# Two mixture-of-experts layers around causal attention with rotary positions and LayerNorm

A Trainium2 kernel in Tile, and a series of changes to it. Each change is traced through the code, then its result is given.

The kernel works on eight sequences of 1024 tokens in groups of four 128-token tiles, and `run` calls a table of jobs slot by slot, 18 slots to a period. Dense groups send every token through all 16 experts on TensorE and scale the hidden rows by routing weights. Two sorted chunks instead scatter rows to DRAM by expert, run blocks of them with the owning expert's weights, and gather the results back. One PSUM tile is split by hand into eight banks, with `hold` and `other_bank` choosing free ones. Tile supplies the semaphores and gives each tagged tile one of its tag's buffers, while `tc.manual_schedule()` keeps the job order that the code sets.

## The inputs

The reference program's inputs, by name, type and shape:

~~~text
L0_attn_x: float32 [8, 1024, 128]
L0_attn_w_q: float32 [128, 128]
L0_attn_w_k: float32 [128, 128]
L0_attn_w_v: float32 [128, 128]
L0_ffn_input_ids: int32 [2, 64]
L0_ffn_gate_w: float32 [16, 128]
L0_ffn_gate_b: float32 [16]
L0_ffn_w13: float32 [16, 128, 128]
L0_ffn_w2: float32 [16, 128, 64]
L0_ffn_w13_s: float32 [128, 128]
L0_ffn_w2_s: float32 [128, 64]
~~~

## The kernel

This version passes the check below.

~~~python
import math
from contextlib import ExitStack
import concourse.bass as bass
import concourse.tile as tile
from concourse import mybir
from concourse.ap import dram_disjoint_views
from concourse.masks import make_causal_mask, make_identity, make_upper_triangular
from concourse._compat import with_exitstack
F32 = mybir.dt.float32
I32 = mybir.dt.int32
AF = mybir.ActivationFunctionType
ALU = mybir.AluOpType
AX = mybir.AxisListType
PSUM = bass.MemoryType.PSUM
P = 128
TOPK = 4
ROUTE_SCALE = 2.5
LN_EPS = 1e-5
TAKEN = 3.0e38
PAD = -3.0e38
MASKED = -1.0e30
@with_exitstack
def kernel_body(
    ctx: ExitStack,
    tc: tile.TileContext,
    x: bass.AP,
    w_qkv: bass.AP,
    gate_w: bass.AP,
    gate_b: bass.AP,
    w_gate: bass.AP,
    w_up: bass.AP,
    w_sh: bass.AP,
    w_down: bass.AP,
    w_sh_down: bass.AP,
    rope: bass.AP,
    w_table: bass.AP,
    out: bass.AP,
):
    nc = tc.nc
    B, S, D = x.shape
    E = gate_w.shape[1]
    I = w_sh_down.shape[0]
    NT = S // P
    GT = 4
    NG = NT // GT
    W = GT * P
    EI = E * I
    NP = EI // P
    SCALE = 1.0 / math.sqrt(D)
    assert D == P and 2 * I == P and NG == 2 and B == 8
    const = ctx.enter_context(tc.tile_pool(name="const", bufs=1))
    xpool = ctx.enter_context(tc.tile_pool(name="xpool", bufs=5))
    sort = ctx.enter_context(tc.tile_pool(name="sort", bufs=2))
    store = ctx.enter_context(tc.tile_pool(name="store", bufs=1, space=bass.MemoryType.DRAM))
    ln = ctx.enter_context(tc.tile_pool(name="ln", bufs=2))
    small = ctx.enter_context(tc.tile_pool(name="small", bufs=2))
    work = ctx.enter_context(tc.tile_pool(name="work", bufs=3))
    big = ctx.enter_context(tc.tile_pool(name="big", bufs=2))
    att = ctx.enter_context(tc.tile_pool(name="att", bufs=2))
    dram = ctx.enter_context(tc.tile_pool(name="dram", bufs=3, space=bass.MemoryType.DRAM))
    ps_all = ctx.enter_context(tc.tile_pool(name="ps_all", bufs=1, space=PSUM))
    psum = ps_all.tile([P, 8 * W], F32, name="psum")
    def bank(i, n=1):
        return psum[:, i * W : (i + n) * W]
    held = {n: set() for n in range(8)}
    by_age = [6, 7, 1, 2, 3, 4, 5]
    now = [-1]
    def other_bank():
        for n in by_age:
            free = not held[n] & {now[0] - 1, now[0], now[0] + 1} and now[0] >= 0
            if n > 5 or free:
                by_age.remove(n)
                by_age.append(n)
                return bank(n)
    def tiles_of(ap):
        return ap.rearrange("p (j q) -> p j q", q=P)
    ident = const.tile([P, P], F32, name="ident")
    make_identity(nc, ident)
    causal = const.tile([P, P], F32, name="causal")
    make_causal_mask(nc, causal, MASKED)
    neg_half = const.tile([P, GT], F32, name="neg_half")
    nc.gpsimd.memset(neg_half, -0.5)
    biased = []
    for n in range(4):
        bi = const.tile([P, GT, E + TOPK], F32, name=f"biased{n}")
        nc.gpsimd.memset(bi[:, :, E:], PAD)
        biased.append(bi)
    tri = const.tile([P, P], F32, name="tri")
    make_upper_triangular(nc, tri, 1.0, diag=False)
    ones = const.tile([P, P], F32, name="ones")
    nc.gpsimd.memset(ones, 1.0)
    CB = 2
    CT = CB * NT
    NS = CT * TOPK + E
    counts_i = const.tile([P, CT], I32, name="counts_i")
    nc.gpsimd.iota(counts_i, pattern=[[P, CT]], base=0, channel_multiplier=0)
    number_i = const.tile([P, 1], I32, name="number_i")
    nc.gpsimd.iota(number_i, pattern=[[0, 1]], base=0, channel_multiplier=1)
    counts = const.tile([P, CT], F32, name="counts")
    nc.gpsimd.tensor_copy(counts, counts_i)
    number = const.tile([P, 1], F32, name="number")
    nc.gpsimd.tensor_copy(number, number_i)
    LEAD = 8
    sums = []
    for n in range(2):
        sm = const.tile([P, LEAD + CT, E], F32, name=f"sums{n}")
        nc.gpsimd.memset(sm[:, :LEAD, :], 0.0)
        es = const.tile([P, LEAD + E], F32, name=f"esums{n}")
        nc.gpsimd.memset(es[:, :LEAD], 0.0)
        sums.append((sm, es))
    zeros = sums[0][0][:, :LEAD, :].rearrange("p t e -> p (t e)")
    ctx.enter_context(tc.manual_schedule())
    xs, mvs = [None] * B, {}
    def load_x(b, g):
        if g == 0:
            xs[b] = xpool.tile([P, NT, D], F32, tag="x", name=f"x{b}")
        tiles = slice(g * GT, (g + 1) * GT)
        nc.sync.dma_start(
            out=xs[b][:, tiles, :], in_=x[b].rearrange("(t p) d -> p t d", p=P)[:, tiles, :]
        )
    load_x(0, 0)
    SW = P // GT
    gw = const.tile([P, SW], F32, name="gw")
    nc.vector.memset(gw[:, E:], 0.0)
    nc.scalar.dma_start(out=gw[:, :E], in_=gate_w)
    gb = const.tile([P, E], F32, name="gb")
    nc.scalar.dma_start(out=gb, in_=gate_b.broadcast_to([P, E]))
    ws = const.tile([P, 2 * I], F32, name="ws")
    nc.scalar.dma_start(out=ws, in_=w_sh)
    wg = const.tile([P, EI], F32, name="wg")
    wu = const.tile([P, EI], F32, name="wu")
    for n in range(2):
        cols = slice(n * EI // 2, (n + 1) * EI // 2)
        nc.scalar.dma_start(out=wg[:, cols], in_=w_gate[:, cols])
        nc.scalar.dma_start(out=wu[:, cols], in_=w_up[:, cols])
    load_x(0, 1)
    load_x(1, 0)
    wd = const.tile([P, NP, D], F32, name="wd")
    nc.sync.dma_start(out=wd, in_=w_down.rearrange("(n p) d -> p n d", p=P))
    wsd = const.tile([P, 2, D], F32, name="wsd")
    for n in range(2):
        rows = slice(n * I, (n + 1) * I)
        nc.vector.memset(wsd[rows, 1 - n, :], 0.0)
        nc.sync.dma_start(out=wsd[rows, n, :], in_=w_sh_down)
    wqkv = const.tile([P, 3, D], F32, name="wqkv")
    cs = const.tile([P, 2, S], F32, name="cs")
    for n in range(19):
        nc.tensor.matmul(bank(2)[:, :P], ident, ident, start=True, stop=True)
    def stats(key, b, tiles):
        if key not in mvs:
            mvs[key] = small.tile([P, NT, 2], F32, tag="mv", name=f"mv_{key}", bufs=16)
        for t in tiles:
            st = small.tile([P, 6], F32, tag="st", name=f"st_{key}_{t}", bufs=3)
            nc.vector.bn_stats(st, xs[b][:, t, :])
            nc.vector.bn_aggr(mvs[key][:, t, :], st)
    def deviation(key, g):
        tiles = slice(g * GT, (g + 1) * GT)
        rstd = small.tile([P, GT], F32, tag="rstd", name=f"rs_{key}_{g}", bufs=6)
        nc.vector.tensor_scalar(rstd, mvs[key][:, tiles, 1], LN_EPS, None, ALU.add)
        nc.gpsimd.tensor_tensor(rstd, rstd, neg_half, ALU.pow)
        return rstd
    def normed(key, b, g, rstd, tag="xn", bufs=3):
        xn = ln.tile([P, GT, D], F32, tag=tag, name=f"xn_{key}_{g}", bufs=bufs)
        for j in range(GT):
            t = g * GT + j
            nc.vector.tensor_scalar(
                xn[:, j, :], xs[b][:, t, :], mvs[key][:, t, 0:1], rstd[:, j : j + 1],
                ALU.subtract, ALU.mult,
            )
        return xn
    def transposed(key, g, xn, hT):
        pt = other_bank()
        for j in range(GT):
            nc.tensor.transpose(tiles_of(pt)[:, j, :], xn[:, j, :], ident)
        nc.scalar.copy(hT, pt)
    class Group:
        chunk = None
        def __init__(self, layer, b, g, n):
            self.layer, self.b, self.g, self.n = layer, b, g, n
            self.nm = f"{layer}_{b}_{g}"
            self.key = f"f{layer}_{b}"
        def norm_a(self):
            self.rstd = deviation(self.key, self.g)
        def norm_b(self):
            self.xn = normed(self.key, self.b, self.g, self.rstd)
        def turn(self):
            self.hT = ln.tile([P, W], F32, tag="hT", name=f"hT_{self.nm}")
            transposed(self.key, self.g, self.xn, self.hT)
        def route_a(self):
            lt = other_bank()[:, :P]
            for j in range(GT):
                nc.tensor.matmul(
                    lt[j * SW : (j + 1) * SW, :], gw, self.hT[:, j * P : (j + 1) * P],
                    start=True, stop=True, tile_position=(0, j * SW),
                )
            self.lt = small.tile([P, P], F32, tag="lt", name=f"lt_{self.nm}", bufs=1)
            nc.scalar.copy(self.lt, lt)
        def route_b(self):
            self.lg = other_bank()[:, :P]
            nc.tensor.transpose(self.lg, self.lt, ident)
        def score(self):
            self.sc = small.tile([P, GT, E], F32, tag="sc", name=f"sc_{self.nm}")
            lg = self.lg.rearrange("p (j e) -> p j e", e=SW)[:, :, :E]
            nc.scalar.activation(self.sc, lg, AF.Exp, scale=-1.0)
        def top_a(self):
            nc.vector.tensor_scalar(self.sc, self.sc, 1.0, None, ALU.add)
            nc.vector.reciprocal(self.sc, self.sc)
            self.bi = biased[self.n % 2 + (2 if self.chunk else 0)]
            nc.vector.tensor_tensor(
                self.bi[:, :, :E], self.sc, gb.unsqueeze(1).broadcast_to([P, GT, E]), ALU.add
            )
            self.m8 = small.tile([P, GT, 8], F32, tag="m8", name=f"m8_{self.nm}")
            for j in range(GT):
                nc.vector.max(self.m8[:, j, :], self.bi[:, j, :E])
            nc.vector.memset(self.m8[:, :, TOPK:], PAD)
        def top_b(self):
            self.rp = small.tile([P, GT, E + TOPK], F32, tag="rp", name=f"rp_{self.nm}")
            for j in range(GT):
                nc.vector.match_replace(
                    self.rp[:, j, :], self.m8[:, j, :], self.bi[:, j, :], TAKEN
                )
        def top_c(self):
            sel = small.tile([P, GT, E], F32, tag="sel", name=f"sel_{self.nm}")
            nc.vector.tensor_tensor(sel, self.rp[:, :, :E], self.bi[:, :, :E], ALU.not_equal)
            nc.vector.tensor_tensor(sel, sel, self.sc, ALU.mult)
            tot = small.tile([P, GT], F32, tag="tot", name=f"tot_{self.nm}", bufs=3)
            nc.vector.tensor_reduce(tot, sel, AX.X, ALU.add)
            nc.vector.reciprocal(tot, tot)
            self.comb = small.tile([P, E, GT], F32, tag="comb", name=f"comb_{self.nm}")
            nc.vector.scalar_tensor_tensor(
                self.comb.rearrange("p e t -> p t e"), sel, ROUTE_SCALE,
                tot.unsqueeze(2).broadcast_to([P, GT, E]), ALU.mult, ALU.mult,
            )
        def spread(self):
            n = E * GT
            ct = other_bank()[:, :P]
            nc.tensor.transpose(ct[:n, :], self.comb.rearrange("p e t -> p (e t)"), ident)
            cT = small.tile([P, P], F32, tag="cT", name=f"cT_{self.nm}", bufs=1)
            nc.scalar.copy(cT[:n, :], ct[:n, :])
            cd = dram.tile([E, W], F32, tag="cd", name=f"cd_{self.nm}")
            nc.sync.dma_start(out=cd.rearrange("e (t p) -> (e t) p", p=P), in_=cT[:n, :])
            self.pairs = cd.rearrange("(n h) s -> h n s", h=2)
            self.cb = [None] * 2
        def load_weights(self, half, parts=1):
            N = NP // 2
            cb = big.tile([P, N, W], F32, tag="cb", name=f"cb_{self.nm}_{half}")
            self.cb[half] = cb
            for q in range(parts):
                ns = slice(q * N // parts, (q + 1) * N // parts)
                src = slice(half * N + ns.start, half * N + ns.stop)
                for h in range(2):
                    nc.sync.dma_start(
                        out=cb[h * I : (h + 1) * I, ns, :],
                        in_=self.pairs[h, src, :].unsqueeze(0).broadcast_to([I, N // parts, W]),
                    )
        def gate(self, k):
            units = slice(k * P, (k + 1) * P)
            nc.tensor.matmul(
                bank(2 * (k % 2) + 1), wg[:, units], self.hT, start=True, stop=True
            )
        def up(self, k):
            if k == 0:
                self.hidT = big.tile([P, NP, W], F32, tag="hidT", name=f"hidT_{self.nm}", bufs=1)
            nm = f"{self.nm}_{k}"
            units = slice(k * P, (k + 1) * P)
            g_ps, u_ps = bank(2 * (k % 2) + 1), bank(2 * (k % 2))
            if self.n > 0 or k > 0:
                self.gate(k)
            nc.tensor.matmul(u_ps, wu[:, units], self.hT, start=True, stop=True)
            sg = work.tile([P, W], F32, tag="sg", name=f"sg_{nm}")
            nc.scalar.activation(sg, g_ps, AF.Silu)
            hid = self.hidT[:, k, :]
            nc.vector.tensor_tensor(hid, u_ps, sg, ALU.mult)
        def weigh(self, k):
            hid = self.hidT[:, k, :]
            cb = self.cb[2 * k // NP][:, k % (NP // 2), :]
            engine = nc.vector if self.n >= NPER - 4 and k % 2 else nc.gpsimd
            engine.tensor_tensor(hid, hid, cb, ALU.mult)
        def y_of(self, j):
            return bank(0 if self.n < NPER - 1 or j < GT // 2 else 1)[:, j * P : (j + 1) * P]
        def down(self, k, tiles=range(GT)):
            for j in tiles:
                nc.tensor.matmul(
                    self.y_of(j), self.hidT[:, k, j * P : (j + 1) * P], wd[:, k, :],
                    start=(k == 0 and self.n == 0 and j == tiles[0]),
                    stop=(k == NP - 1 and j == tiles[-1]),
                )
        def down_shared(self, tiles=range(GT)):
            for j in tiles:
                nc.tensor.matmul(
                    self.y_of(j), self.sh[:, j * P : (j + 1) * P], wsd[:, self.n % 2, :],
                    start=(self.n > 0 and j == tiles[0]), stop=False,
                )
        def add(self, tiles=range(GT), queue=nc.sync):
            n = 0 if tiles[0] == 0 else 1
            y = tiles_of(bank(n))[:, tiles[0] : tiles[-1] + 1, :]
            ts = slice(self.g * GT + tiles[0], self.g * GT + tiles[-1] + 1)
            xg = xs[self.b][:, ts, :]
            nc.vector.scalar_tensor_tensor(xg, y, 0.5, xg, ALU.mult, ALU.add)
            if self.layer == 1:
                queue.dma_start(
                    out=out[self.b].rearrange("(t p) d -> p t d", p=P)[:, ts, :], in_=xg
                )
    class Shared:
        def __init__(self, pair):
            self.pair = pair
        def up(self):
            self.h = work.tile([P, W], F32, tag="sh", name=f"sh_{self.pair[0].nm}", bufs=1)
            for n, gr in enumerate(self.pair):
                s_ps = other_bank()
                nc.tensor.matmul(s_ps, ws, gr.hT, start=True, stop=True)
                ss = work.tile([P, W], F32, tag="sg", name=f"ss_{gr.nm}")
                nc.scalar.activation(ss[I:, :], s_ps[:I, :], AF.Silu)
                nc.vector.tensor_tensor(
                    self.h[n * I : (n + 1) * I, :], s_ps[I:, :], ss[I:, :], ALU.mult
                )
                gr.sh = self.h
    class SortedGroup(Group):
        def __init__(self, layer, b, g, n, chunk):
            super().__init__(layer, b, g, n)
            self.chunk = chunk
            self.tiles = slice(n * GT, (n + 1) * GT)
            self.got = {}
        def norm_b(self):
            self.xn = normed(self.key, self.b, self.g, self.rstd, "xnc", CB * NG + 2)
        def turn(self):
            self.hT = ln.tile([P, W], F32, tag="hTs", name=f"hT_{self.nm}", bufs=3)
            transposed(self.key, self.g, self.xn, self.hT)
        def top_c(self):
            chosen = self.chunk.chosen[:, self.tiles, :]
            nc.vector.tensor_tensor(chosen, self.rp[:, :, :E], self.bi[:, :, :E], ALU.not_equal)
            sel = small.tile([P, GT, E], F32, tag="sel", name=f"sel_{self.nm}")
            nc.vector.tensor_tensor(sel, chosen, self.sc, ALU.mult)
            tot = small.tile([P, GT], F32, tag="tot", name=f"tot_{self.nm}", bufs=3)
            nc.vector.tensor_reduce(tot, sel, AX.X, ALU.add)
            nc.vector.reciprocal(tot, tot)
            nc.vector.scalar_tensor_tensor(
                self.chunk.comb[:, self.tiles, :], sel, 0.5 * ROUTE_SCALE,
                tot.unsqueeze(2).broadcast_to([P, GT, E]), ALU.mult, ALU.mult,
            )
        def shared_up(self):
            p = other_bank()
            nc.tensor.matmul(p, ws, self.hT, start=True, stop=True)
            ss = work.tile([P, W], F32, tag="sg", name=f"ss_{self.nm}")
            nc.scalar.activation(ss[I:, :], p[:I, :], AF.Silu)
            self.h = work.tile([P, W], F32, tag="hs", name=f"sh_{self.nm}", bufs=2)
            nc.vector.tensor_tensor(self.h[:I, :], p[I:, :], ss[I:, :], ALU.mult)
        def shared(self):
            y = other_bank()
            for j in range(GT):
                cols = slice(j * P, (j + 1) * P)
                nc.tensor.matmul(
                    y[:, cols], self.h[:I, cols], wsd[:I, 0, :], start=True, stop=True
                )
            tiles = slice(self.g * GT, (self.g + 1) * GT)
            xg = xs[self.b][:, tiles, :]
            nc.vector.scalar_tensor_tensor(xg, tiles_of(y), 0.5, xg, ALU.mult, ALU.add)
            self.kept = dram.tile([P, GT, D], F32, tag="kept", name=f"kept_{self.nm}", bufs=8)
            nc.sync.dma_start(out=self.kept, in_=xg)
        def fetch(self):
            self.x = sort.tile([P, GT, D], F32, tag="xr", name=f"xr_{self.nm}", bufs=1)
            nc.sync.dma_start(out=self.x, in_=self.kept)
        def gather(self, j, k):
            if k == 0:
                self.got[j] = sort.tile([P, TOPK, D], F32, tag="got", name=f"got_{self.nm}_{j}")
            t = self.n * GT + j
            nc.gpsimd.indirect_dma_start(
                out=self.got[j][:, k, :], out_offset=None, in_=self.chunk.results,
                in_offset=bass.IndirectOffsetOnAxis(ap=self.chunk.place[:, t, k : k + 1], axis=0),
            )
        def gathered(self, j):
            t = self.n * GT + j
            xt = self.x[:, j, :]
            for k in range(TOPK):
                nc.vector.scalar_tensor_tensor(
                    xt, self.got[j][:, k, :], self.chunk.weight[:, t, k : k + 1], xt,
                    ALU.mult, ALU.add,
                )
            if j == GT - 1:
                tiles = slice(self.g * GT, (self.g + 1) * GT)
                nc.sync.dma_start(
                    out=out[self.b].rearrange("(t p) d -> p t d", p=P)[:, tiles, :], in_=self.x
                )
    class Chunk:
        def __init__(self, n, layer, batches):
            self.n = n
            self.groups = [
                SortedGroup(layer, b, g, NG * m + g, self)
                for m, b in enumerate(batches) for g in range(NG)
            ]
            self.rows = store.tile([NS * P, D], F32, name=f"rows{n}")
            self.views = dram_disjoint_views(self.rows, CT * TOPK)
            self.results = store.tile([NS * P, D], F32, name=f"results{n}")
        def clear(self, part, parts):
            n = NS * P // parts
            nc.sync.dma_start(
                out=self.rows[part * n : (part + 1) * n, :].rearrange("(p a) d -> p a d", p=P),
                in_=zeros.unsqueeze(1).broadcast_to([P, n // P, D]),
            )
        def begin(self):
            n = self.n
            self.chosen = sort.tile([P, CT, E], F32, tag="chosen", name=f"chosen{n}", bufs=1)
            self.comb = sort.tile([P, CT, E], F32, tag="combc", name=f"combc{n}", bufs=1)
        def sums_of(self, k, steps, first):
            for m, d in enumerate(steps):
                a, b = sums[m % 2][k], sums[(m + 1) % 2][k]
                n = a.shape[1] - LEAD
                nc.vector.tensor_tensor(
                    b[:, LEAD:], a[:, LEAD:], a[:, LEAD - d : LEAD - d + n], ALU.add
                )
            return sums[len(steps) % 2][k]
        def count(self):
            flat = self.chosen.rearrange("p t e -> p (t e)")
            pk = other_bank()
            n = CT * E
            nc.tensor.matmul(pk[:, :n], ones, flat, start=True, stop=True)
            nc.tensor.matmul(pk[:, n : 2 * n], tri, flat, start=True, stop=True)
            nc.vector.tensor_copy(
                sums[0][0][:, LEAD:, :], pk[:, :n].rearrange("p (t e) -> p t e", e=E)
            )
            at = self.at = sort.tile([P, CT, E], F32, tag="at", name=f"at{self.n}", bufs=1)
            run_ = self.sums_of(0, (1, 2, 4, 8), None)
            nc.vector.tensor_tensor(
                at, pk[:, n : 2 * n].rearrange("p (t e) -> p t e", e=E),
                run_[:, LEAD - 1 : LEAD - 1 + CT, :], ALU.add,
            )
            tot = run_[:, LEAD + CT - 1, :]
            above = work.tile([P, E, CT], F32, tag="sg", name=f"above{self.n}")
            nc.vector.tensor_tensor(
                above, tot.unsqueeze(2).broadcast_to([P, E, CT]),
                counts.unsqueeze(1).broadcast_to([P, E, CT]), ALU.is_gt,
            )
            nc.vector.tensor_reduce(sums[0][1][:, LEAD:], above, AX.X, ALU.add)
            ends = self.ends = self.sums_of(1, (1, 2, 4, 8), None)
            base = small.tile([P, E], F32, tag="base", name=f"base{self.n}", bufs=1)
            nc.vector.tensor_scalar(
                base, ends[:, LEAD - 1 : LEAD - 1 + E], float(P), 1.0, ALU.mult, ALU.add
            )
            upto = small.tile([P, E], F32, tag="upto", name=f"upto{self.n}", bufs=1)
            nc.vector.tensor_scalar(upto, ends[:, LEAD:], number, None, ALU.is_le)
            owner = small.tile([P, 1], F32, tag="owner", name=f"owner{self.n}", bufs=1)
            nc.vector.tensor_reduce(owner, upto, AX.X, ALU.add)
            self.owners = small.tile([P, SW], F32, tag="owners", name=f"ows{self.n}", bufs=1)
            nc.vector.tensor_scalar(
                self.owners, owner.broadcast_to([P, SW]), E - 1.0, None, ALU.min
            )
            nc.vector.tensor_tensor(
                at, at, base.unsqueeze(1).broadcast_to([P, CT, E]), ALU.add
            )
            nc.vector.tensor_tensor(at, at, self.chosen, ALU.mult)
        def places(self):
            self.top = sort.tile([P, CT, 8], F32, tag="top8", name=f"top8_{self.n}")
            for t in range(CT):
                nc.vector.max(self.top[:, t, :], self.at[:, t, :])
            self.place = sort.tile([P, CT, TOPK], I32, tag="place", name=f"place{self.n}")
            nc.vector.tensor_scalar(
                self.place, self.top[:, :, :TOPK], -1.0, None, ALU.add
            )
            op = other_bank()[:SW, :P]
            nc.tensor.matmul(op, self.owners, ident, start=True, stop=True)
            self.owner = sort.tile([1, P], I32, tag="owner", name=f"owner_i{self.n}")
            nc.vector.tensor_scalar(self.owner, op[:1, :], float(D), None, ALU.mult)
        def weights(self, m):
            if m == 0:
                self.weight = sort.tile([P, CT, TOPK], F32, tag="wk", name=f"wk{self.n}")
            tiles = slice(m * GT, (m + 1) * GT)
            eq = work.tile([P, GT, TOPK, E], F32, tag="sg", name=f"eq{self.n}_{m}")
            shape = [P, GT, TOPK, E]
            nc.vector.tensor_tensor(
                eq, self.at[:, tiles, :].unsqueeze(2).broadcast_to(shape),
                self.top[:, tiles, :TOPK].unsqueeze(3).broadcast_to(shape), ALU.is_equal,
            )
            nc.vector.tensor_tensor(
                eq, eq, self.comb[:, tiles, :].unsqueeze(2).broadcast_to(shape), ALU.mult
            )
            nc.vector.tensor_reduce(self.weight[:, tiles, :], eq, AX.X, ALU.add)
        def scatter(self, t, k):
            nc.gpsimd.indirect_dma_start(
                out=self.views[t * TOPK + k],
                out_offset=bass.IndirectOffsetOnAxis(ap=self.place[:, t, k : k + 1], axis=0),
                in_=self.groups[t // GT].xn[:, t % GT, :], in_offset=None,
            )
    class Rows:
        def __init__(self, chunk, i):
            self.chunk, self.i, self.nm = chunk, i, f"{chunk.n}_{i}"
        def load(self):
            self.x, self.w = [], []
            for h in range(2):
                q = 2 * self.i + h
                x = sort.tile([P, GT, D], F32, tag="xs", name=f"xs{self.nm}_{h}")
                nc.sync.dma_start(
                    out=x,
                    in_=self.chunk.rows[q * W : (q + 1) * W, :].rearrange("(t p) d -> p t d", p=P),
                )
                w = sort.tile([P, GT, 2 * D], F32, tag="wt", name=f"wt{self.nm}_{h}", bufs=4)
                _, rows = nc.values_load_multi_w_load_instructions(
                    self.chunk.owner[0:1, q * GT : (q + 1) * GT], engines=[mybir.EngineType.SP],
                    min_val=0, max_val=(E - 1) * D,
                    skip_runtime_bounds_check_because="the owner is held below the number of experts",
                )
                for j, row in enumerate(rows):
                    nc.sync.dma_start(out=w[:, j, :], in_=w_table[bass.ds(row, D), :])
                self.x.append(x)
                self.w.append(w)
        def turn(self):
            self.hT = []
            for h in range(2):
                hT = ln.tile([P, W], F32, tag="hTs", name=f"hTs{self.nm}_{h}", bufs=3)
                pt = other_bank()
                for j in range(GT):
                    nc.tensor.transpose(tiles_of(pt)[:, j, :], self.x[h][:, j, :], ident)
                (nc.scalar.copy, nc.vector.tensor_copy)[h](hT, pt)
                self.hT.append(hT)
        def up(self):
            self.h = work.tile([P, W], F32, tag="hs", name=f"hs{self.nm}", bufs=2)
            for h in range(2):
                p = other_bank()
                for j in range(GT):
                    cols = slice(j * P, (j + 1) * P)
                    nc.tensor.matmul(
                        p[:, cols], self.w[h][:, j, :D], self.hT[h][:, cols], start=True, stop=True
                    )
                ss = work.tile([P, W], F32, tag="sg", name=f"sq{self.nm}_{h}")
                nc.scalar.activation(ss[I:, :], p[:I, :], AF.Silu)
                nc.vector.tensor_tensor(
                    self.h[h * I : (h + 1) * I, :], p[I:, :], ss[I:, :], ALU.mult
                )
        def down(self):
            ps = [other_bank(), other_bank()]
            for j in range(GT):
                for h in range(2):
                    rows, cols = slice(h * I, (h + 1) * I), slice(j * P, (j + 1) * P)
                    nc.tensor.matmul(
                        ps[h][:, cols], self.h[rows, cols], self.w[h][rows, j, D:],
                        start=True, stop=True, tile_position=(h * I, 0),
                    )
            for h in range(2):
                q = 2 * self.i + h
                y = sort.tile([P, GT, D], F32, tag="ysb", name=f"ysb{self.nm}_{h}", bufs=2)
                (nc.scalar.copy, nc.vector.tensor_copy)[h](y, tiles_of(ps[h]))
                nc.sync.dma_start(
                    out=self.chunk.results[q * W : (q + 1) * W, :].rearrange(
                        "(t p) d -> p t d", p=P
                    ),
                    in_=y,
                )
    class Heads:
        def __init__(self, b):
            self.b, self.key = b, f"a{b}"
        def deviations(self):
            self.rstd = [deviation(self.key, g) for g in range(NG)]
            b = self.b
            self.q = att.tile([P, S], F32, tag="q", name=f"q_{b}")
            self.k = att.tile([P, S], F32, tag="k", name=f"k_{b}")
            self.v = att.tile([P, NT, D], F32, tag="v", name=f"v_{b}")
            self.rl = small.tile([P, NT], F32, tag="rl", name=f"rl_{b}", bufs=3)
            self.hT = ln.tile([P, S], F32, tag="hTa", name=f"hT_{self.key}", bufs=1)
            self.xn = [None] * NG
        def norm(self, g):
            self.xn[g] = normed(self.key, self.b, g, self.rstd[g])
        def turn(self, g):
            transposed(self.key, g, self.xn[g], self.hT[:, g * W : (g + 1) * W])
        def project(self, w, g):
            nm = f"{'qk'[w]}_{self.b}_{g}"
            r = (self.q, self.k)[w]
            cols = slice(g * W, (g + 1) * W)
            p = other_bank()
            nc.tensor.matmul(p, wqkv[:, w, :], self.hT[:, cols], start=True, stop=True)
            H = D // 2
            other = work.tile([P, W], F32, tag="sg", name=f"o_{nm}")
            nc.scalar.copy(other[:H, :], p[H:, :])
            nc.scalar.copy(other[H:, :], p[:H, :])
            nc.vector.tensor_tensor(r[:, cols], p, cs[:, 0, cols], ALU.mult)
            nc.gpsimd.tensor_tensor(other, other, cs[:, 1, cols], ALU.mult)
            nc.gpsimd.tensor_tensor(r[:, cols], r[:, cols], other, ALU.add)
        def values(self, g):
            pv = tiles_of(other_bank())
            for j in range(GT):
                t = g * GT + j
                nc.tensor.matmul(
                    pv[:, j, :], self.hT[:, t * P : (t + 1) * P], wqkv[:, 2, :],
                    start=True, stop=True,
                )
            nc.scalar.copy(self.v[:, g * GT : (g + 1) * GT, :], pv)
    class Query:
        def __init__(self, heads, i):
            self.h, self.i, self.b = heads, i, heads.b
            self.nm = f"{heads.b}_{i}"
        def scores(self, first):
            h, i = self.h, self.i
            width = self.width = (i + 1) * P
            s = self.s = bank(first, 2)
            for c in range(0, width, W):
                e = min(c + W, width)
                nc.tensor.matmul(
                    s[:, c:e], h.q[:, i * P : width], h.k[:, c:e], start=True, stop=True
                )
            diag = s[:, i * P : width]
            nc.vector.tensor_tensor(diag, diag, causal, ALU.add)
            top = self.top = small.tile([P, 1], F32, tag="top", name=f"top_{self.nm}", bufs=4)
            nc.vector.tensor_reduce(top, s[:, :width], AX.X, ALU.max)
            nc.vector.tensor_scalar(top, top, -SCALE, None, ALU.mult)
        def exp(self):
            self.pr = att.tile([P, S], F32, tag="pr", name=f"pr_{self.nm}")
            nc.scalar.activation(
                self.pr[:, : self.width], self.s[:, : self.width], AF.Exp, bias=self.top,
                scale=SCALE, accum_out=self.h.rl[:, self.i : self.i + 1],
            )
        def turn(self, half):
            if half == 0:
                self.prT = att.tile([P, NT, P], F32, tag="prT", name=f"prT_{self.nm}")
                rl = self.h.rl[:, self.i : self.i + 1]
                nc.vector.reciprocal(rl, rl)
            k = half * GT
            n = min(GT, self.i + 1 - k)
            if n <= 0:
                return
            tp = tiles_of(other_bank())
            for j in range(n):
                nc.tensor.transpose(
                    tp[:, j, :], self.pr[:, (k + j) * P : (k + j + 1) * P], ident
                )
            if half == 0:
                nc.scalar.copy(self.prT[:, k : k + n, :], tp[:, :n, :])
            else:
                nc.vector.tensor_copy(self.prT[:, k : k + n, :], tp[:, :n, :])
        def attend(self):
            i = self.i
            o = other_bank()[:, :D]
            for j in range(i + 1):
                nc.tensor.matmul(
                    o, self.prT[:, j, :], self.h.v[:, j, :], start=(j == 0), stop=(j == i)
                )
            xt = xs[self.b][:, i, :]
            nc.vector.scalar_tensor_tensor(
                xt, o, self.h.rl[:, i : i + 1], xt, ALU.mult, ALU.add
            )
            stats(f"f1_{self.b}", self.b, [i])
    SCATTER = (58, 50)
    GATHER = ((18 * 16 + 11, 50), (18 * 19 + 8, 58))
    SORTED = 2 * CB
    order = [(0, b) for b in range(B)] + [(1, b) for b in range(SORTED, B)]
    NPER = NG * len(order)
    groups = [
        Group(layer, b, g, 2 * n + g) for n, (layer, b) in enumerate(order) for g in range(NG)
    ]
    heads = [Heads(b) for b in range(B)]
    chunks = [Chunk(n, 1, range(n * CB, (n + 1) * CB)) for n in range(SORTED // CB)]
    jobs = {}
    def at(p, slot, *fs):
        jobs.setdefault((p, slot), []).extend(fs)
    slots = [f"U{k}" for k in range(NP + 1)] + [f"D{k}" for k in range(NP + 1)]
    def when(p, slot):
        return p * len(slots) + slots.index(slot)
    def place_of(n):
        return n // len(slots), slots[n % len(slots)]
    def hold(banks, first, last):
        for n in banks:
            held[n] |= set(range(when(*first), when(*last) + 1))
    hold((1,), (NPER - 1, "D0"), (NPER - 1, "D8"))
    for p in range(NPER):
        hold((0,), (p, "U1"), (p, "D8"))
        hold((1,), (p, "U1"), (p, "U8"))
        hold((2, 3), (p, "U1"), (p, "D1"))
    turn_of = {(gr.layer, gr.b, gr.g): p for p, gr in enumerate(groups)}
    starts, done = {}, {}
    for n in range(B * NT):
        b, i, p = n // NT, n % NT, 3 + n // 4
        starts.setdefault(b, p)
        q = Query(heads[b], i)
        s, first, e, t0, t1, a = (
            ((p, "U2"), 4, (p, "U4"), (p, "U6"), (p, "U7"), (p, "D0")),
            ((p, "U6"), 4, (p, "U8"), (p, "D2"), (p, "D3"), (p, "D5")),
            ((p, "D2"), 2, (p, "D4"), (p, "D7"), (p, "D8"), (p + 1, "U1")),
            ((p, "D5"), 4, (p, "D7"), (p + 1, "U2"), (p + 1, "U3"), (p + 1, "U5")),
        )[n % 4]
        at(*s, lambda q=q, first=first: q.scores(first))
        hold((first, first + 1), s, e)
        at(*e, q.exp)
        at(*t0, lambda q=q: q.turn(0))
        at(*t1, lambda q=q: q.turn(1))
        at(*a, q.attend)
        done[b, i] = when(*a)
    for b in range(B):
        h, st = heads[b], starts[b]
        p = st - 1
        assert when(turn_of[0, b, 1] + 1, "U7") < when(p, "U8")
        at(p, "U8", h.deviations)
        at(p, "D0", lambda h=h: h.norm(0))
        at(p, "D2", lambda h=h: h.norm(1))
        at(p, "D3", lambda h=h: h.turn(0))
        at(p, "D5", lambda h=h: h.turn(1))
        for w in range(2):
            at(p, ("D6", "D7")[w], lambda h=h, w=w: h.project(w, 0))
            at(st, ("U4", "U5")[w], lambda h=h, w=w: h.project(w, 1))
        at(p, "D8", lambda h=h: h.values(0))
        at(st, "U6", lambda h=h: h.values(1))
    for p, gr in enumerate(groups):
        steps = (
            gr.norm_a, gr.norm_b, gr.turn, gr.route_a, gr.route_b, gr.score, gr.top_a, gr.top_b,
            gr.top_c, gr.spread, lambda gr=gr: gr.load_weights(0), lambda gr=gr: gr.load_weights(1),
        )
        if p == 1:
            steps = steps[1:]
            places = [(0, s) for s in ("U3", "U5", "U6", "U8", "D0", "D1", "D2", "D3", "D4", "D5", "D6")]
        else:
            places = [(p - 2, s) for s in ("U5", "D1", "D4", "D5", "D7", "D7", "D8", "D8")]
            places += [(p - 1, "U1"), (p - 1, "U3"), (p - 1, "U6"), (p - 1, "D3")]
        if p > 0:
            for f, place in zip(steps, places):
                at(*place, f)
        if gr.layer == 1:
            for t in range(gr.g * GT, (gr.g + 1) * GT):
                assert done[gr.b, t] < when(p - 2, "U5")
        if p % 2 == 0:
            pair = Shared(groups[p : p + 2])
            if p == 0:
                at(0, "D0", pair.up)
                at(0, "D3", gr.down_shared)
            else:
                jobs[p, "U0"] = [pair.up] + jobs.get((p, "U0"), [])
        if gr.layer == 0:
            t = gr.g * GT
            for s in ("U5", "U7"):
                at(p + 1, s, lambda b=gr.b, t=t: stats(f"a{b}", b, (t, t + 1)))
                t += 2
    PER = len(slots)
    for c, chunk in enumerate(chunks):
        first = 5 + 4 * c
        at(first, "U6", chunk.begin)
        for m, gr in enumerate(chunk.groups):
            p = first + m
            for t in range(gr.g * GT, (gr.g + 1) * GT):
                assert done[gr.b, t] < when(p, "U6"), (gr.b, t)
            steps = (
                gr.norm_a, gr.norm_b, gr.turn, gr.route_a, gr.shared_up, gr.route_b, gr.score,
                gr.shared, gr.top_a, gr.top_b, gr.top_c,
            )
            places = ("U6", "U7", "D0", "D1", "D2", "D3", "D3", "D4", "D4", "D5", "D6")
            for f, s in zip(steps, places):
                at(p, s, f)
        p = first + 3
        at(p, "D7", chunk.count)
        at(p, "D8", chunk.places)
        for m in range(CB * NG):
            at(p + 1, f"U{m + 3}", lambda chunk=chunk, m=m: chunk.weights(m))
        for n in range(10):
            at(first - 4 + n // 3, f"D{n % 3 + 2}", lambda chunk=chunk, n=n: chunk.clear(n, 10))
        n0 = when(p + 1, "U0")
        for n in range(CT * TOPK):
            at(*place_of(n0 + n * SCATTER[c] // 64), lambda chunk=chunk, n=n: chunk.scatter(n // TOPK, n % TOPK))
        n1 = n0 + SCATTER[c] + 3
        for i in range(NS // 8):
            r = Rows(chunk, i)
            m = n1 + 3 + 3 * i
            at(*place_of(m - 3), r.load)
            at(*place_of(m), r.turn)
            at(*place_of(m + 1), r.up)
            at(*place_of(m + 3), r.down)
        n2 = max(n1 + 3 + 3 * (NS // 8) + 2, GATHER[c][0])
        for m, gr in enumerate(chunk.groups):
            for j in range(GT):
                for k in range(TOPK):
                    n = (m * GT + j) * TOPK + k
                    if j == 0 and k == 2:
                        at(*place_of(n2 + n * GATHER[c][1] // 64), gr.fetch)
                    at(
                        *place_of(n2 + n * GATHER[c][1] // 64),
                        lambda gr=gr, j=j, k=k: gr.gather(j, k),
                    )
                at(
                    *place_of(n2 + n * GATHER[c][1] // 64 + 2),
                    lambda gr=gr, j=j: gr.gathered(j),
                )
    for b in range(2, B):
        p = turn_of[0, b, 0]
        for g in range(NG):
            at(p - 3, "D2", lambda b=b, g=g: load_x(b, g))
            at(
                p + g - 3, "D8" if g == 0 else "D6",
                lambda b=b, g=g: stats(f"f0_{b}", b, range(g * GT, (g + 1) * GT)),
            )
    at(0, "U4", lambda: stats("f0_1", 1, range(GT)))
    at(0, "D6", lambda: stats("f0_1", 1, range(GT, NT)))
    def load_attention():
        nc.sync.dma_start(out=wqkv, in_=w_qkv)
        nc.sync.dma_start(out=cs, in_=rope)
    def run(p, slot):
        now[0] = when(p, slot)
        for f in jobs.pop((p, slot), []):
            f()
    gr = groups[0]
    stats("f0_0", 0, range(GT))
    gr.norm_a()
    gr.norm_b()
    gr.turn()
    gr.route_a()
    gr.gate(0)
    gr.route_b()
    gr.score()
    gr.top_a()
    gr.top_b()
    gr.top_c()
    jobs[0, "U2"] = [
        lambda: gr0.spread(), lambda: gr0.load_weights(0, 2), lambda: gr0.load_weights(1, 2), lambda: stats("f0_0", 0, range(GT, NT)), groups[1].norm_a,
        lambda: load_x(1, 1), load_attention, lambda: gr0.weigh(0),
    ] + jobs.get((0, "U2"), [])
    gr0 = gr
    for p, gr in enumerate(groups):
        run(p, "U0")
        for k in range(NP):
            gr.up(k)
            if p == 0 and k < 2:
                run(p, f"U{k + 1}")
                if k == 1:
                    gr.weigh(k)
            else:
                gr.weigh(k)
                run(p, f"U{k + 1}")
        if p == NPER - 1:
            for tiles, queue in ((range(GT // 2), nc.scalar), (range(GT // 2, GT), nc.sync)):
                gr.down_shared(tiles)
                for k in range(NP):
                    gr.down(k, tiles)
                gr.add(tiles, queue)
            break
        if p > 0:
            gr.down_shared()
        for k in range(NP + 1):
            if k < NP:
                gr.down(k)
            if k == NP - 1:
                gr.add()
            run(p, f"D{k}")
    for p in (NPER, NPER + 1):
        for slot in slots:
            run(p, slot)
    assert not jobs, sorted(jobs)
def kernel(
    L0_attn_x,
    L0_attn_w_q,
    L0_attn_w_k,
    L0_attn_w_v,
    L0_ffn_input_ids,
    L0_ffn_gate_w,
    L0_ffn_gate_b,
    L0_ffn_w13,
    L0_ffn_w2,
    L0_ffn_w13_s,
    L0_ffn_w2_s,
):
    import numpy as np
    import concourse.bacc as bacc
    from concourse.bass_utils import run_bass_kernel_spmd
    x = np.asarray(L0_attn_x)
    B, S, D = x.shape
    E, I2, _ = L0_ffn_w13.shape
    I = I2 // 2
    def transposed(w):
        return np.ascontiguousarray(np.asarray(w).T)
    def halves(w):
        w = np.asarray(w)
        return np.concatenate([w[0::2], w[1::2]], axis=0)
    w_qkv = np.stack(
        [transposed(halves(L0_attn_w_q)), transposed(halves(L0_attn_w_k)), transposed(L0_attn_w_v)],
        axis=1,
    )
    w13 = np.asarray(L0_ffn_w13)
    w2t = np.asarray(L0_ffn_w2).transpose(0, 2, 1)
    i = np.arange(D // 2, dtype=np.float32)
    theta = np.power(np.float32(10000.0), np.float32(-2.0) * (i - np.float32(1.0)) / np.float32(D))
    angle = np.arange(S, dtype=np.float32)[None, :] * theta[:, None]
    cos, sin = np.cos(angle), np.sin(angle)
    rope = np.stack(
        [np.concatenate([cos, cos], axis=0), np.concatenate([sin, -sin], axis=0)], axis=1
    )
    arrays = {
        "x": x,
        "w_qkv": w_qkv,
        "gate_w": transposed(L0_ffn_gate_w),
        "gate_b": np.asarray(L0_ffn_gate_b).reshape(1, E),
        "w_gate": transposed(w13[:, :I].reshape(E * I, D)),
        "w_up": transposed(w13[:, I:].reshape(E * I, D)),
        "w_sh": transposed(L0_ffn_w13_s),
        "w_down": np.asarray(L0_ffn_w2).transpose(0, 2, 1).reshape(E * I, D),
        "w_sh_down": transposed(L0_ffn_w2_s),
        "rope": rope,
        "w_table": np.concatenate(
            [w13.transpose(0, 2, 1)] + [np.concatenate([w2t, w2t], axis=1)], axis=2
        ).reshape(E * D, 2 * D),
    }
    arrays = {f"in_{name}": np.ascontiguousarray(a) for name, a in arrays.items()}
    nc = bacc.Bacc("TRN2", target_bir_lowering=False, num_devices=1)
    args = [
        nc.dram_tensor(name, a.shape, mybir.dt.from_np(a.dtype), kind="ExternalInput").ap()
        for name, a in arrays.items()
    ]
    args.append(nc.dram_tensor("out_x", x.shape, F32, kind="ExternalOutput").ap())
    with tile.TileContext(nc) as tc:
        kernel_body(tc, *args)
    r = run_bass_kernel_spmd(nc, [arrays], core_ids=[0])
    return r.results[0]["out_x"]
~~~

## The check

Each version is built for the chip and then run in the instruction-level simulator with its race detector on. The run must end, and the outputs must be finite and agree with the reference within bounds. A version can fail by a data race (a PSUM bank conflict among them), a semaphore race, a deadlock, NaN or inf, wrong values, a read of memory that it has not written, or a refusal by the build. The simulator fills memory that was never written with NaN and refuses most reads of bytes that still belong to an earlier tile. Tile gives a tile its slot at its first write; tiles of one tag take their slots in the order in which the code first writes them, while other ready work may be reordered; a deadlock over slots is found when the kernel is built.

## Change 1, to the kernel above

~~~diff
--- before.py
+++ after.py
@@ -193,7 +193,7 @@
                     lt[j * SW : (j + 1) * SW, :], gw, self.hT[:, j * P : (j + 1) * P],
                     start=True, stop=True, tile_position=(0, j * SW),
                 )
-            self.lt = small.tile([P, P], F32, tag="lt", name=f"lt_{self.nm}", bufs=1)
+            self.lt = small.tile([P, P], F32, tag="lt", name=f"lt_{self.nm}", bufs=2)
             nc.scalar.copy(self.lt, lt)
         def route_b(self):
             self.lg = other_bank()[:, :P]
@@ -223,7 +223,7 @@
             sel = small.tile([P, GT, E], F32, tag="sel", name=f"sel_{self.nm}")
             nc.vector.tensor_tensor(sel, self.rp[:, :, :E], self.bi[:, :, :E], ALU.not_equal)
             nc.vector.tensor_tensor(sel, sel, self.sc, ALU.mult)
-            tot = small.tile([P, GT], F32, tag="tot", name=f"tot_{self.nm}", bufs=3)
+            tot = small.tile([P, GT], F32, tag="tot", name=f"tot_{self.nm}")
             nc.vector.tensor_reduce(tot, sel, AX.X, ALU.add)
             nc.vector.reciprocal(tot, tot)
             self.comb = small.tile([P, E, GT], F32, tag="comb", name=f"comb_{self.nm}")
@@ -235,7 +235,7 @@
             n = E * GT
             ct = other_bank()[:, :P]
             nc.tensor.transpose(ct[:n, :], self.comb.rearrange("p e t -> p (e t)"), ident)
-            cT = small.tile([P, P], F32, tag="cT", name=f"cT_{self.nm}", bufs=1)
+            cT = small.tile([P, P], F32, tag="cT", name=f"cT_{self.nm}", bufs=2)
             nc.scalar.copy(cT[:n, :], ct[:n, :])
             cd = dram.tile([E, W], F32, tag="cd", name=f"cd_{self.nm}")
             nc.sync.dma_start(out=cd.rearrange("e (t p) -> (e t) p", p=P), in_=cT[:n, :])
@@ -307,8 +307,9 @@
         def up(self):
             self.h = work.tile([P, W], F32, tag="sh", name=f"sh_{self.pair[0].nm}", bufs=1)
             for n, gr in enumerate(self.pair):
-                s_ps = other_bank()
-                nc.tensor.matmul(s_ps, ws, gr.hT, start=True, stop=True)
+                nc.tensor.matmul(bank(5 - n), ws, gr.hT, start=True, stop=True)
+            for n, gr in enumerate(self.pair):
+                s_ps = bank(5 - n)
                 ss = work.tile([P, W], F32, tag="sg", name=f"ss_{gr.nm}")
                 nc.scalar.activation(ss[I:, :], s_ps[:I, :], AF.Silu)
                 nc.vector.tensor_tensor(
~~~

The change gives `lt` and `cT` two buffers, gives `tot` in `Group.top_c` the pool default, and has `Shared.up` issue both matmuls into banks 5 and 4 before reading either. Two things are to be checked: whether banks 4 and 5 hold nothing still to be read when `Shared.up` writes them, and whether each `tot` tile keeps its slot until its last read, with `SortedGroup.top_c` still asking for three.

`bank(5 - n)` gives banks 5 and 4. `pair.up` stands first in `(p, "U0")` for even `p`, and in `(0, "D0")` for the first pair. Queries hold banks 4 and 5 over U2–U4, U6–U8 and D5–D7, starting in period 3; `gate` and `up` use banks 0 to 3. A bank from `other_bank` is read in the slot that takes it, except for the second group's `lg`, taken in `(0, "U8")` and read in `(0, "D0")` after `pair.up`. Following `by_age`, that one is bank 6. Nothing in banks 4 or 5 is still to be read.

In `Group.top_c` a `tot` tile is written by `tensor_reduce` and last read by the `scalar_tensor_tensor` of the same call, so two buffers would suffice there. The first group's `top_c`, called before the period loop, gives tag `tot` of pool `small` the default, 2. `SortedGroup.top_c` first runs in `(5, "D6")` and names the same pool and tag with `bufs=3`. One tag shares one set of slots and cannot have both counts, so the build stops there.

Verdict: the build refuses it.

Result: the version was refused by the build.

~~~text
AssertionError: In a pool, same tags must have the same bufs, align_bytes and offset, but bufs 3 != 2 or align_bytes 32 != 32 or offset None != None for tot
  line 901, in kernel: kernel_body(tc, *args)
  line 835, in kernel_body: run(p, f"D{k}")
  line 792, in run: f()
  line 335, in top_c: tot = small.tile([P, GT], F32, tag="tot", name=f"tot_{self.nm}", bufs=3)
~~~

## Change 2, to the kernel above

This one passes the check and is taken as given; a later change starts from it.

~~~diff
--- before.py
+++ after.py
@@ -757,7 +757,7 @@
             at(*place_of(m), r.turn)
             at(*place_of(m + 1), r.up)
             at(*place_of(m + 3), r.down)
-        n2 = max(n1 + 3 + 3 * (NS // 8) + 2, GATHER[c][0])
+        n2 = max(n1 + 3 + 4 * (NS // 8) + 1, GATHER[c][0])
         for m, gr in enumerate(chunk.groups):
             for j in range(GT):
                 for k in range(TOPK):
~~~

## Change 3, on top of change 2

~~~diff
--- before.py
+++ after.py
@@ -484,7 +484,7 @@
         def __init__(self, chunk, i):
             self.chunk, self.i, self.nm = chunk, i, f"{chunk.n}_{i}"
         def load(self):
-            self.x, self.w = [], []
+            self.x = []
             for h in range(2):
                 q = 2 * self.i + h
                 x = sort.tile([P, GT, D], F32, tag="xs", name=f"xs{self.nm}_{h}")
@@ -492,6 +492,11 @@
                     out=x,
                     in_=self.chunk.rows[q * W : (q + 1) * W, :].rearrange("(t p) d -> p t d", p=P),
                 )
+                self.x.append(x)
+        def load_experts(self):
+            self.w = []
+            for h in range(2):
+                q = 2 * self.i + h
                 w = sort.tile([P, GT, 2 * D], F32, tag="wt", name=f"wt{self.nm}_{h}", bufs=4)
                 _, rows = nc.values_load_multi_w_load_instructions(
                     self.chunk.owner[0:1, q * GT : (q + 1) * GT], engines=[mybir.EngineType.SP],
@@ -500,7 +505,6 @@
                 )
                 for j, row in enumerate(rows):
                     nc.sync.dma_start(out=w[:, j, :], in_=w_table[bass.ds(row, D), :])
-                self.x.append(x)
                 self.w.append(w)
         def turn(self):
             self.hT = []
@@ -637,7 +641,7 @@
             )
             stats(f"f1_{self.b}", self.b, [i])
     SCATTER = (58, 50)
-    GATHER = ((18 * 16 + 11, 50), (18 * 19 + 8, 58))
+    GATHER = ((18 * 16 + 11, 50), (18 * 19, 62))
     SORTED = 2 * CB
     order = [(0, b) for b in range(B)] + [(1, b) for b in range(SORTED, B)]
     NPER = NG * len(order)
@@ -752,7 +756,8 @@
         n1 = n0 + SCATTER[c] + 3
         for i in range(NS // 8):
             r = Rows(chunk, i)
-            m = n1 + 3 + 3 * i
+            m = n1 + 3 + 4 * i
+            at(*place_of(m - 5), r.load_experts)
             at(*place_of(m - 3), r.load)
             at(*place_of(m), r.turn)
             at(*place_of(m + 1), r.up)
~~~

The change moves the expert-weight loads of `Rows.load` into `load_experts`, spaces the row blocks four slots apart, and gives the second chunk's gathers a new start and pace. Two things are to be checked: whether each `wt` tile's slot has been released by an earlier `down` when `load_experts` writes it, and whether the first chunk's last `gathered` precedes the second chunk's first `fetch` into the single `xr` buffer.

Block `i` runs `load_experts` at `n1 - 2 + 4 * i`, and block `i - 2` runs `down` at that same index, appended by an earlier trip of the loop. Four `wt` buffers hold two blocks, so the slot being refilled has had its last reader.

For the first chunk `n2` is 299. At 50/64 slot per gather, its last group's `gathered(2)` falls at 347 and `gathered(3)` at 350. For the second, `n2` is max(331, 342) = 342, with `fetch` at 343 and `gathered(0)` at 346. The fetch precedes the last reader of the only `xr` buffer.

The first chunk's `got` for tile 2 and the second chunk's for tile 0 are both asked for at 342, and they hold both buffers once the first chunk's `gathered(1)` at 343 has released tile 1's. At 345 the first chunk's `got` for tile 3 needs one. One is freed by the second chunk's `gathered(0)`; the other by `gathered(2)`, queued behind it on VectorE in code order. That `gathered(0)` needs the fetch, which needs the one `xr` buffer, which needs `gathered(3)`, which needs the `got` for tile 3. The circle is closed.

Verdict: it deadlocks.

Result: the version deadlocked.

~~~text
DeadlockException: Deadlock detected!
Tile xr_1_2_0_8287 (needed by I-8288, InstDMACopy from kernel.py::362) is waiting for a slot of tag 'xr' of pool 'sort' (bufs=1); all of that tag's slots are held by xr_1_1_1_8178.
Tile got_1_1_1_3_8330 (needed by I-8333, InstDMACopy from kernel.py::367) is waiting for a slot of tag 'got' of pool 'sort' (bufs=2); all of that tag's slots are held by got_1_1_1_2_8243, got_1_2_0_0_8247.
If the tiles on a line above must be live at the same time, raise bufs= for their tag or give some of them another tag.
  line 904, in kernel: with tile.TileContext(nc) as tc:
~~~

## Change 4, to the kernel above

~~~diff
--- before.py
+++ after.py
@@ -320,7 +320,6 @@
             super().__init__(layer, b, g, n)
             self.chunk = chunk
             self.tiles = slice(n * GT, (n + 1) * GT)
-            self.got = {}
         def norm_b(self):
             self.xn = normed(self.key, self.b, self.g, self.rstd, "xnc", CB * NG + 2)
         def turn(self):
@@ -362,10 +361,10 @@
             nc.sync.dma_start(out=self.x, in_=self.kept)
         def gather(self, j, k):
             if k == 0:
-                self.got[j] = sort.tile([P, TOPK, D], F32, tag="got", name=f"got_{self.nm}_{j}")
+                self.got = sort.tile([P, TOPK, D], F32, tag="got", name=f"got_{self.nm}_{j}")
             t = self.n * GT + j
             nc.gpsimd.indirect_dma_start(
-                out=self.got[j][:, k, :], out_offset=None, in_=self.chunk.results,
+                out=self.got[:, k, :], out_offset=None, in_=self.chunk.results,
                 in_offset=bass.IndirectOffsetOnAxis(ap=self.chunk.place[:, t, k : k + 1], axis=0),
             )
         def gathered(self, j):
@@ -373,7 +372,7 @@
             xt = self.x[:, j, :]
             for k in range(TOPK):
                 nc.vector.scalar_tensor_tensor(
-                    xt, self.got[j][:, k, :], self.chunk.weight[:, t, k : k + 1], xt,
+                    xt, self.got[:, k, :], self.chunk.weight[:, t, k : k + 1], xt,
                     ALU.mult, ALU.add,
                 )
             if j == GT - 1:
~~~

The change replaces the dictionary `self.got`, keyed by `j`, with a single attribute that `gather` sets at `k == 0` and `gathered` reads. Two things are to be checked: whether `self.got` still names the tile of token tile `j` when `gathered(j)` runs, and whether each of the two `got` slots is released by its last reader before a later `gather` writes it.

For the first chunk `n2` is 299, and gather number `n` of the chunk is placed at `n2 + n * 50 // 64`. The first group's tile 0 has `n` = 0 to 3, so its last gather is at 301 and `gathered(0)` at 303. Tile 1 has `n` = 4 to 7, placed at 302, 302, 303 and 304. `gather(1, 0)` therefore rebinds `self.got` at 302, one slot before `gathered(0)` reads it.

At 303 `gathered(0)` was appended before `gather(1, 2)`, because the loop over `j` adds it first. It reads `self.got[:, k, :]` for `k` = 0 to 3 from tile 1's buffer, where only `k` = 0 and 1 have been written. The read at `k` = 2 reaches bytes that no earlier instruction filled, so no dependency can order it.

The two slots themselves still circulate: tile 0's buffer now has no reader and is free after `gather(0, 3)`, before tile 2 first asks at 305. On a chip too, tile 0 would add tile 1's rows.

Verdict: it reads memory that it has not written, or goes out of bounds.

Result: the version read memory that it had not written, or went out of bounds.

~~~text
RuntimeError: Attempt to read data for sbuf tensor got_1_0_0_1_7027 (id: 1206) accessed memory that's uninitialized
~~~

## Change 5, to the kernel above

~~~diff
--- before.py
+++ after.py
@@ -53,8 +53,8 @@
     sort = ctx.enter_context(tc.tile_pool(name="sort", bufs=2))
     store = ctx.enter_context(tc.tile_pool(name="store", bufs=1, space=bass.MemoryType.DRAM))
     ln = ctx.enter_context(tc.tile_pool(name="ln", bufs=2))
-    small = ctx.enter_context(tc.tile_pool(name="small", bufs=2))
-    work = ctx.enter_context(tc.tile_pool(name="work", bufs=3))
+    small = ctx.enter_context(tc.tile_pool(name="small", bufs=3))
+    work = ctx.enter_context(tc.tile_pool(name="work", bufs=4))
     big = ctx.enter_context(tc.tile_pool(name="big", bufs=2))
     att = ctx.enter_context(tc.tile_pool(name="att", bufs=2))
     dram = ctx.enter_context(tc.tile_pool(name="dram", bufs=3, space=bass.MemoryType.DRAM))
@@ -108,7 +108,8 @@
         es = const.tile([P, LEAD + E], F32, name=f"esums{n}")
         nc.gpsimd.memset(es[:, :LEAD], 0.0)
         sums.append((sm, es))
-    zeros = sums[0][0][:, :LEAD, :].rearrange("p t e -> p (t e)")
+    zeros = const.tile([P, P], F32, name="zeros")
+    nc.gpsimd.memset(zeros, 0.0)
     ctx.enter_context(tc.manual_schedule())
     xs, mvs = [None] * B, {}
     def load_x(b, g):
@@ -150,7 +151,7 @@
         if key not in mvs:
             mvs[key] = small.tile([P, NT, 2], F32, tag="mv", name=f"mv_{key}", bufs=16)
         for t in tiles:
-            st = small.tile([P, 6], F32, tag="st", name=f"st_{key}_{t}", bufs=3)
+            st = small.tile([P, 6], F32, tag="st", name=f"st_{key}_{t}")
             nc.vector.bn_stats(st, xs[b][:, t, :])
             nc.vector.bn_aggr(mvs[key][:, t, :], st)
     def deviation(key, g):
~~~

The change raises the default buffer counts of `small` and `work` by one, lets `st` take that default, and makes `zeros` a constant tile with its own memset. Two things are to be checked: whether all pools together still fit in a partition of SBUF, and whether `zeros` has the shape `clear` broadcasts and is filled before `clear` first reads it.

`NG == 2` makes `S` 1024, and the old `zeros` view, 8·`E` wide against `D` = 128, makes `E` 16. In bytes per partition, with tiles padded to 32, `const` now takes 31,072, `xpool` 20,480, `sort` 36,864 and `ln` 32,768. `small` takes 6,592, because `sc`, `m8`, `rp`, `sel` and `comb` each gain a buffer. `work` takes 14,336, because `sg` goes from three to four buffers of 2,048, and `big` takes 32,768. Together that is 174,880.

The Trainium skill, on its page "SBUF — State Buffer", leaves about 208 KiB usable, so about 38,000 bytes remain for the last SBUF pool. `att` holds two buffers each of `q`, `k`, `v`, `pr` and `prT` at 4,096 bytes, which is 40,960. It does not fit.

`zeros` is `[P, P]`, and `clear` broadcasts it to `[P, 8, D]` with `D == P`. Its memset precedes every `clear` in the code, so that place holds. The build stops at the allocation of `att`.

Verdict: the build refuses it.

Result: the version was refused by the build.

~~~text
ValueError: Not enough space for pool "att" with 40 kb per partition, max_allocated=0 in MemoryType.SB. There was 37.0625 kb per partition left
  Pool allocated at kernel.py:59
  line 901, in kernel: kernel_body(tc, *args)
~~~
